# A change to a kernel

A Trainium2 kernel in Tile for eight cores. Each change is traced through the code before it is run; then its result is given, and at the end why.

## The inputs

From the reference program:

~~~python
kernel_name = 'mk_seq_postln_d1_jaxref_r8_450cb3'
_drawn_inputs = setup_float32
def setup_float32(seed: int=0):
    np.random.seed(seed)
    _w = jnp.asarray
    def _L0_attn_setup():
        import jax, jax.numpy as jnp
        import numpy as np
        import math
        EMBED_DIM = 128
        NUM_HEADS = 16
        HEAD_DIM = EMBED_DIM // NUM_HEADS
        key = jax.random.key(0)
        ks = jax.random.split(key, 5)
        B, S, D = (2, 256, EMBED_DIM)
        s = 1.0 / math.sqrt(D)
        x = jax.random.normal(ks[0], (B, S, D), dtype=jnp.float32)
        W_qkv = jax.random.normal(ks[1], (3 * D, D), dtype=jnp.float32) * s
        b_qkv = jax.random.normal(ks[2], (3 * D,), dtype=jnp.float32) * 0.01
        W_out = jax.random.normal(ks[3], (D, D), dtype=jnp.float32) * s
        b_out = jax.random.normal(ks[4], (D,), dtype=jnp.float32) * 0.01
        return {'x': x, 'W_qkv': W_qkv, 'b_qkv': b_qkv, 'W_out': W_out, 'b_out': b_out}
    _L0_attn_in = _L0_attn_setup()
    def _L0_ffn_setup():
        import jax, jax.numpy as jnp
        import numpy as np
        TOP_K = 8
        key = jax.random.key(0)
        ks = jax.random.split(key, 6)
        B, S, D, F, E = (2, 128, 128, 64, 64)
        x = jax.random.normal(ks[0], (B, S, D), dtype=jnp.float32)
        centroids = jax.random.normal(ks[1], (E, D), dtype=jnp.float32) * 0.05
        expert_biases = jnp.zeros((E,), dtype=jnp.float32)
        Ws_up = jax.random.normal(ks[2], (D, F), dtype=jnp.float32) / np.sqrt(D)
        Ws_down = jax.random.normal(ks[3], (F, D), dtype=jnp.float32) / np.sqrt(F)
        W_up = jax.random.normal(ks[4], (E, D, F), dtype=jnp.float32) / np.sqrt(D)
        W_down = jax.random.normal(ks[5], (E, F, D), dtype=jnp.float32) / np.sqrt(F)
        return {'x': x, 'centroids': centroids, 'expert_biases': expert_biases, 'Ws_up': Ws_up, 'Ws_down': Ws_down, 'W_up': W_up, 'W_down': W_down}
    _L0_ffn_in = _L0_ffn_setup()
    _d = {'L0_attn_x': _L0_attn_in['x'], 'L0_attn_W_qkv': _L0_attn_in['W_qkv'], 'L0_attn_b_qkv': _L0_attn_in['b_qkv'], 'L0_attn_W_out': _L0_attn_in['W_out'], 'L0_attn_b_out': _L0_attn_in['b_out'], 'L0_ffn_centroids': _L0_ffn_in['centroids'], 'L0_ffn_expert_biases': _L0_ffn_in['expert_biases'], 'L0_ffn_Ws_up': _L0_ffn_in['Ws_up'], 'L0_ffn_Ws_down': _L0_ffn_in['Ws_down'], 'L0_ffn_W_up': _L0_ffn_in['W_up'], 'L0_ffn_W_down': _L0_ffn_in['W_down']}
    _x0 = _d['L0_attn_x']
    _d['L0_attn_x'] = jax.random.normal(jax.random.fold_in(jax.random.key(0), 1), (4, 1024, 128), dtype=_x0.dtype)
    del _x0
    return _d
def setup_float32(seed=0):
    import zlib
    import numpy as np
    out = dict(_drawn_inputs(seed))
    spreads = {'L0_ffn_expert_biases': (0.0, 0.1)}
    factors = {}
    for name, (base, spread) in spreads.items():
        noise = np.random.default_rng([zlib.crc32(name.encode()), seed]).standard_normal(out[name].shape)
        drawn = base * np.exp(spread * noise) if base else spread * noise
        out[name] = jnp.asarray(drawn.astype(out[name].dtype))
    for name, factor in factors.items():
        out[name] = (out[name] * factor).astype(out[name].dtype)
    return out
def setup_inputs():
    return {k: jnp.asarray(v).astype(jnp.bfloat16) for k, v in setup_float32(0).items()}
~~~

## The kernel

This version passes the check below. Parts that the changes do not touch are left out, as marked.

~~~python
from collections import deque
from itertools import chain
import numpy as np
import ml_dtypes
import concourse.bass as bass
import concourse.tile as tile
from concourse import mybir
from concourse.masks import make_identity
BF = mybir.dt.bfloat16
F32 = mybir.dt.float32
ACTF = mybir.ActivationFunctionType
ALU = mybir.AluOpType
AX = mybir.AxisListType
ET = mybir.EngineType
S = 1024
H = 16
E = 64
# ... lines 18 to 30 stand in the diff
TORD = (3, 2, 1, 0)
def input_shard_spec():
    return {"L0_attn_x": (("core_a", "core_b"), None, None)}
def _bf(a):
    return np.asarray(a, dtype=np.float32).astype(ml_dtypes.bfloat16)
def _tables():
    slopes = 2.0 ** (-0.5 * np.arange(H))
    ct = np.zeros((128, 3, 4), np.float32)
    tabs = np.zeros((128, S + NQ + 2 * NB), np.float32)
    u = np.arange(S)
    halves = (((u // 128) * 128).astype(np.float32), (u % 128).astype(np.float32))
    k = np.arange(128)
    d = np.abs(k[:, None] - k[None, :])
    mask = np.zeros((128, H, 128), np.float32)
    for h in range(H):
        t, g = divmod(h, 4)
        b = 32 * g
        v = slopes[h] * np.sqrt(8.0)
        mask[:, h, :] = np.exp(-slopes[h] * d)
        if h < NB:
            tabs[b:b + 8, S + NQ + NB * t + h] = 1.0
        ct[b + 8, 0, t] = 1.0
        ct[b + 8, 1:3, t] = float(_bf(-SHIFT * np.sqrt(8.0)))
        for i in range(3):
            p = float(_bf(v))
            v -= p
            for j in range(2):
                ct[b + 15 + 2 * i + j, 0, t] = p
                tabs[b + 9 + 2 * i + j, :S] = halves[j]
                tabs[b + 15 + 2 * i + j, S:S + NQ] = -halves[j][:NQ]
                for w, sg in ((1, 1.0), (2, -1.0)):
                    ct[b + 9 + 2 * i + j, w, t] = sg * p
    pt = np.zeros((8, 128, 256), np.float32)
    for core in range(8):
        if core % 2 == 0:
            pt[core, :, :128] = np.eye(128)
        else:
            pt[core, :, 128:] = np.eye(128)[:, ::-1]
    return ct, _bf(tabs), _bf(mask), _bf(pt)
# ... lines 70 to 97 left out
def kernel(tc, ins, outs):
# ... lines 99 to 108 left out
    slope_d = nc.inline_tensor(
        np.concatenate([np.tile(slopes[None, :], (128, 1)), ((rows >= 0) & (rows < KD)).astype(np.float32)], axis=1), name="slope_tab"
# ... lines 111 to 121 left out
    ):
        def st(shape, dt, name):
            return cst.tile(shape, dt, name=name)
        xs = st([128, 8, 128], BF, "xs")
        pt = st([128, 256], BF, "pt")
        wq = st([128, 3, 128], BF, "wq")
        idb = st([128, 128], BF, "idb")
        ctab = st([128, 3, 4], F32, "ctab")
        tabs = st([128, S + NQ + 2 * NB], BF, "tabs")
        bcol = st([128, 2], BF, "bcol")
        idpad = st([128, 4, 128], BF, "idpad")
        mask = st([128, H, 128], BF, "mask")
# ... lines 134 to 137 left out
        ebias = st([128, E], BF, "ebias")
        wsu = st([128, 64], BF, "wsu")
        wsd = st([64, 128], BF, "wsd")
        wu = st([128, E, 64], BF, "wu")
        wd = st([128, 32, 128], BF, "wd")
        bq = ins["L0_attn_b_qkv"]
        make_identity(nc, idb[:])
        nc.scalar.dma_start(out=wq[:], in_=ins["L0_attn_W_qkv"].rearrange("(a p) d -> p a d", p=128))
        nc.scalar.dma_start(out=xs[:, 0:4, :], in_=x[0, 0:512].rearrange("(b p) d -> p b d", p=128))
        nc.sync.dma_start(out=pt[:], in_=pt_d[bass.ds(pid, 1)].rearrange("o p f -> (o p) f"))
        nc.scalar.dma_start(out=xs[:, 4:8, :], in_=x[0, 512:1024].rearrange("(b p) d -> p b d", p=128))
# ... lines 149 to 151 left out
        nc.sync.dma_start(out=mask[:], in_=mask_d[:, :].rearrange("p (h q) -> p h q", h=H))
# ... lines 153 to 156 left out
        nc.sync.dma_start(
            out=ebias[:], in_=ins["L0_ffn_expert_biases"].rearrange("(o e) -> o e", o=1).partition_broadcast(128)
        )
        nc.sync.dma_start(out=wsu[:], in_=ins["L0_ffn_Ws_up"][:, :])
        nc.sync.dma_start(out=wsd[:], in_=ins["L0_ffn_Ws_down"][:, :])
        nc.sync.dma_start(out=wu[:], in_=ins["L0_ffn_W_up"].rearrange("e d f -> d e f"))
        nc.sync.dma_start(out=wd[:], in_=ins["L0_ffn_W_down"].rearrange("(i two) f d -> (two f) i d", two=2))
        wpad = st([128, 2, 4, 128], BF, "wpad")
        nc.vector.memset(wpad[:], 0.0)
        nc.vector.memset(idpad[:], 0.0)
        nc.vector.tensor_copy(
            idpad[:].rearrange("p t (g m) -> p (t g) m", m=32)[:, :, 0:8], idb[:].rearrange("p (h m) -> p h m", m=8)
        )
        vaug = st([128, 8, H, 32], BF, "vaug")
        nc.gpsimd.memset(vaug[:, 0:4], 1.0)
        nc.gpsimd.memset(vaug[:, 4:8], 1.0)
        nhalf = st([128, 4], F32, "nhalf")
        nc.gpsimd.memset(nhalf[:], -0.5)
        onev = st([128, 1], BF, "onev")
# ... lines 176 to 183 stand in the diff
        nc.vector.memset(warm[:], 0.0)
        idf = st([128, 128], F32, "idf")
        pf = st([128, 128], F32, "pf")
        cvec = st([128, 3, 4], F32, "cvec")
        xT = st([128, S], BF, "xT")
        qT = st([128, 2, 4, NQ], BF, "qT")
        kT = st([128, 4, S], BF, "kT")
        wvo = st([128, 2, 128], BF, "wvo")
        x1 = st([128, 4, 128], F32, "x1")
        x1T = st([128, NQ], F32, "x1T")
        x1b = st([128, NQ], BF, "x1b")
        cwT = st([64, NQ], BF, "cwT")
        res = st([128, 4, 128], BF, "res")
        sel = st([64, E, 64], BF, "sel")
        cenT = st([128, 64], F32, "cenT")
        biasb = st([128, 128], F32, "biasb")
        cwb = [st([128, 32, n], BF, f"cwb{g}") for g, (_, n) in enumerate(GROUPS[:-1])]
        at = [st([128, n // 128, H, 8], BF, f"at{g}") for g, (_, n) in enumerate(GROUPS)]
        osb_all = st([128, 4, NQ], F32, "osb")
        osb = [osb_all[:, :, c0:c0 + n] for c0, n in GROUPS]
        def s_tile(name):
            return psS.tile([128, 2, 512], F32, name=name, tag="S")
        sus = []
        for g, (c0, n) in enumerate(GROUPS):
            for t in TORD:
                ua = _units(_segments(c0, c0 + n, 4 * t))
                ub = _units(_segments(c0, c0 + n, 4 * t + 2))
                m = max(len(ua), len(ub))
                for i in range(m):
                    sus.append((g, t, [u[i] if i < len(u) else None for u in (ua, ub)], i == 0, i == m - 1))
        first = {}
        lastu = {}
        for i, (g, t, us, _, _) in enumerate(sus):
            for hh in range(2):
                if us[hh] is not None:
                    lastu[(g, t, hh)] = i
        def scores(i):
            g, t, us, _, _ = sus[i]
            tiles = []
            work = [[], []]
            for hh in range(2):
                if us[hh] is None:
                    tiles.append(None)
                    continue
                sp = s_tile("sp")
                tiles.append(sp)
# ... lines 230 to 242 left out
        def exps(i, tiles):
            g, t, us, _, _ = sus[i]
# ... lines 245 to 254 left out
        def masks(i, ps):
            g, t, us, _, _ = sus[i]
# ... lines 257 to 267 left out
        def exact_attention():
# ... lines 269 to 272 left out
            osx = wk.tile([32, H, 128], F32, name="osx", tag="osx", bufs=1)
            with tc.For_i(0, 4) as jj:
                with tc.For_i(0, 4) as t, tc.For_i(0, 4) as gi:
                    qm = wk.tile([128, 128], BF, name="xqm", tag="xqm", bufs=1)
                    nc.vector.tensor_mul(
                        qm[:], qT[:, 0, bass.ds(t, 1), bass.ds(jj * 128, 128)].rearrange("p o q -> p (o q)"),
                        slope[:, bass.ds(gi + H, 1)].broadcast_to([128, 128]),
                    )
                    vt = wk.tile([128, 8, 32], BF, name="xvt", tag="xvt", bufs=1)
                    nc.vector.tensor_copy(vt[:], vaug[:, :, bass.ds(t * 4 + gi, 1), :].rearrange("p k o m -> p k (o m)"))
                    sp = s_tile("xs")
                    for a in range(2):
                        nc.tensor.matmul(
                            sp[:, a, :], lhsT=qm[:], rhs=kT[:, bass.ds(t, 1), a * 512:(a + 1) * 512].rearrange("p o k -> p (o k)"),
                            start=True, stop=True,
                        )
                    sb = wk.tile([128, 2, 512], F32, name="xsb", tag="xsb", bufs=1)
                    nc.vector.scalar_tensor_tensor(
                        sb[:].rearrange("p a n -> p (a n)"), dist[:, bass.ds(896 - jj * 128, 1024)],
                        slope[:, bass.ds(t * 4 + gi, 1)], sp[:].rearrange("p a n -> p (a n)"), op0=ALU.mult, op1=ALU.add,
                    )
                    mx = wk.tile([128, 1], F32, name="xmx", tag="xmx")
                    nc.vector.tensor_reduce(mx[:], sb[:].rearrange("p a n -> p (a n)"), axis=AX.X, op=ALU.max)
                    nc.vector.tensor_scalar(mx[:], mx[:], -1.0 / RT8, None, op0=ALU.mult)
                    p = wk.tile([128, 2, 512], BF, name="p", tag="p", bufs=8)
                    nc.scalar.activation(p[:], sb[:], ACTF.Exp, bias=mx[:], scale=1.0 / RT8)
                    tp = psS.tile([128, 8, 128], BF, name="xtp", tag="S")
                    pk = p[:].rearrange("p a (k n) -> p (a k) n", n=128)
                    for kb in range(8):
                        nc.tensor.transpose(tp[:, kb, :], pk[:, kb, :], idb[:])
                    p2 = wk.tile([128, 8, 128], BF, name="p", tag="p", bufs=8)
                    nc.vector.tensor_copy(p2[:], tp[:])
                    o = psO.tile([32, 128], F32, name="xo", tag="O")
                    for kb in range(8):
                        nc.tensor.matmul(o[:], lhsT=vt[:, kb, :], rhs=p2[:, kb, :], start=kb == 0, stop=kb == 7)
                    nc.vector.tensor_copy(
                        osx[:, bass.ds(t * 4 + gi, 1), :].rearrange("p o q -> p (o q)"), o[:]
                    )
                for e in range(4):
                    nc.vector.tensor_copy(
                        osb_all[32 * e:32 * e + 32, :, bass.ds(jj * 128, 128)],
                        osx[:].rearrange("p (t g) q -> p t g q", g=4)[:, :, e, :],
                    )
            norm_t(0, 2, 4)
            for g in range(len(GROUPS) - 1):
                for _ in fill_post(g):
                    pass
# ... lines 320 to 325 stand in the diff
            c0, n = GROUPS[g]
            if fst:
                oacc[0] = psO.tile([128, n], F32, name="o", tag="O")
            o = oacc[0]
            work = [[], []]
            for hh in range(2):
                if us[hh] is None:
                    continue
                merged = []
                for kb, a, b, kind, off in us[hh][0]:
                    if merged and merged[-1][0] == kb and merged[-1][2] == a:
                        merged[-1][2] = b
                    else:
                        merged.append([kb, a, b, off])
                for mi, (kb, a, b, off) in enumerate(merged):
                    last = lastu[(g, t, hh)] == i and mi == len(merged) - 1
                    for e in range(2):
                        work[hh].append((kb, a, b, off, 2 * hh + e, e, last))
            for j in range(0, max(len(w) for w in work), 2):
                for hh in range(2):
                    for kb, a, b, off, gi, e, last in work[hh][j:j + 2]:
                        key = (g, t, gi)
                        nc.tensor.matmul(
                            o[32 * gi:32 * gi + 32, a - c0:b - c0],
                            lhsT=vaug[:, kb, 4 * t + gi, :], rhs=ps[hh][:, e, off:off + b - a],
                            start=key not in first, stop=last, skip_group_check=True,
# ... lines 352 to 354 left out
            if lst:
                nc.vector.tensor_copy(osb[g][:, t, :], o[:])
        with tc.manual_schedule(engines={ET.PE, ET.Activation, ET.DVE}):
            nc.scalar.activation(warm[:], warm[:], ACTF.Exp)
            wT = psM.tile([128, 3, 128], BF, name="wT", tag="M")
            for a in range(3):
                nc.tensor.transpose(wT[:, a, :], wq[:, a, :], idb[:])
# ... lines 362 to 366 left out
            nc.scalar.copy(wvo[:, 0, :], wT[:, 2, :])
            xps = []
            for half in range(2):
                xp = s_tile("xp")[:, 0, :]
                xps.append(xp)
# ... lines 372 to 420 left out
            def fill_setup():
                ps = psM.tile([128, 512], F32, name="f", tag="M")
                proj_k(TORD[0], 512, ps[:])
                nc.vector.tensor_copy(idf[:], idb[:])
                yield
                ps = psM.tile([128, 512], F32, name="f", tag="M")
                proj_v(1, ps[:])
                yield
                for t in TORD[1:]:
                    ps = psM.tile([128, 512], F32, name="f", tag="M")
                    proj_k(t, 0, ps[:])
                    yield
                    ps = psM.tile([128, 512], F32, name="f", tag="M")
# ... lines 434 to 436 left out
                    yield
                    ps = psM.tile([128, 512], F32, name="f", tag="M")
                    proj_k(t, 512, ps[:])
                    yield
# ... lines 441 to 443 left out
                nc.vector.tensor_add(pf[:], pt[:, 0:128], pt[:, 128:256])
                nc.gpsimd.tensor_copy(sel[:], idb[0:64, 0:64].unsqueeze(2).broadcast_to([64, E, 64]))
                ps = psM.tile([128, 128], BF, name="f", tag="M")
                nc.tensor.transpose(ps[:], wo[:], idb[:])
                nc.vector.tensor_copy(wvo[:, 1, :], ps[:])
                bvr = wk.tile([128, 128], BF, name="bvr", tag="bvr")
                nc.vector.tensor_copy(bvr[:], bvc[:].broadcast_to([128, 128]))
                yield
                ps = psM.tile([128, 128], F32, name="f", tag="M")
                nc.tensor.matmul(ps[:], lhsT=bvr[:], rhs=wvo[:, 1, :], start=True, stop=True)
                nc.vector.tensor_add(biasb[:], ps[:], boutb[:])
                yield
                ps = psM.tile([128, 64], BF, name="f", tag="M")
                nc.tensor.transpose(ps[:], cen[:], idb[0:64, 0:64])
                nc.vector.tensor_copy(cenT[:], ps[:])
                yield
                yield from guard()
            def guard():
                onesb = tabs[:, S + NQ:].rearrange("p (t h) -> p t h", t=2)
                top = wk.tile([NB, 4], F32, name="gtop", tag="gtop")
                for i, sq in enumerate((sqq, sqk[:, :, 0:512], sqk[:, :, 512:1024])):
                    ps = psM.tile([NB, 512], F32, name="f", tag="M")
                    for t in range(2):
                        nc.tensor.matmul(ps[:], lhsT=onesb[:, t, :], rhs=sq[:, t, :], start=t == 0, stop=t == 1)
                    nc.vector.tensor_reduce(top[:, i:i + 1], ps[:], axis=AX.X, op=ALU.max)
                    yield
# ... lines 470 to 491 stand in the diff
                for t in range(ta, tb):
# ... lines 493 to 513 stand in the diff
                    nc.tensor.transpose(aT[:, j, :], at[g][:, j].rearrange("p h m -> p (h m)"), idb[:])
                attT = attT2 if g == 2 else wk.tile([128, nt, 128], BF, name="attT", tag="attT")
                nc.vector.tensor_copy(attT[:], aT[:])
                return attT
            def fill_post(g):
                c0, n = GROUPS[g]
                nt = n // 128
                j0 = c0 // 128
                if g == 2:
                    attT = attT2
                else:
                    attT = yield from pre_post(g)
                    yield
                z = psM.tile([128, nt, 128], F32, name="z", tag="M")
                for j in range(nt):
                    jj = j0 + j
                    nc.tensor.matmul(z[:, j, :], lhsT=pt[:, 0:128], rhs=xs[:, jj, :], start=True, stop=False)
                    nc.tensor.matmul(z[:, j, :], lhsT=pt[:, 128:256], rhs=xs[:, 7 - jj, :], start=False, stop=False)
                    nc.tensor.matmul(z[:, j, :], lhsT=attT[:, j, :], rhs=wvo[:, 1, :], start=False, stop=True)
                zsb = wk.tile([128, nt, 128], F32, name="zsb", tag="zsb")
                nc.vector.tensor_add(zsb[:], z[:], biasb[:].unsqueeze(1).broadcast_to([128, nt, 128]))
                stats = wk.tile([128, nt, 6], F32, name="stats", tag="stats")
                mv = wk.tile([128, nt, 2], F32, name="mv", tag="mv")
                for j in range(nt):
                    nc.vector.bn_stats(stats[:, j, :], zsb[:, j, :])
                    nc.vector.bn_aggr(mv[:, j, :], stats[:, j, :])
                rstd = rstd_of(mv, nt)
                for j in range(nt):
                    nc.vector.tensor_scalar(
                        x1[:, j0 + j, :], zsb[:, j, :], mv[:, j, 0:1], rstd[:, j:j + 1], op0=ALU.subtract, op1=ALU.mult
                    )
                yield 2
                xt = psM.tile([128, nt, 128], F32, name="xt", tag="M")
                for j in range(nt):
                    nc.tensor.transpose(xt[:, j, :], x1[:, j0 + j, :], pf[:])
                nc.vector.tensor_copy(x1T[:, c0:c0 + n], xt[:].rearrange("p j q -> p (j q)"))
                nc.vector.tensor_copy(x1b[:, c0:c0 + n], x1T[:, c0:c0 + n])
                yield
                af = psM.tile([128, nt, E], F32, name="af", tag="M")
                for j in range(nt):
                    nc.tensor.matmul(
                        af[:, j, :], lhsT=x1T[:, c0 + j * 128:c0 + (j + 1) * 128], rhs=cenT[:], start=True, stop=True
                    )
                bi = wk.tile([128, nt, E], F32, name="bi", tag="bi")
                nc.vector.tensor_add(bi[:], af[:], ebias[:].unsqueeze(1).broadcast_to([128, nt, E]))
                top = wk.tile([128, nt, 8], F32, name="top", tag="top")
                rep = wk.tile([128, nt, E], F32, name="rep", tag="rep")
                for j in range(nt):
                    nc.vector.max(top[:, j, :], bi[:, j, :])
                    nc.vector.match_replace(
                        out=rep[:, j, :], in_to_replace=top[:, j, :], in_values=bi[:, j, :], imm_value=-3.0e38
                    )
                msk = wk.tile([128, nt, E], F32, name="msk", tag="msk")
                nc.vector.tensor_tensor(msk[:], rep[:], bi[:], op=ALU.not_equal)
                yield
                sg = wk.tile([128, nt, E], F32, name="sg", tag="sg")
                nc.scalar.activation(sg[:], af[:], ACTF.Tanh, scale=0.5)
                w2 = wk.tile([128, nt, E], F32, name="w2", tag="w2")
                nc.vector.tensor_scalar(sg[:], sg[:], 0.5, 0.5, op0=ALU.mult, op1=ALU.add)
                nc.vector.tensor_mul(w2[:], sg[:], msk[:])
                sm = wk.tile([128, nt, 1], F32, name="sm", tag="sm")
                nc.vector.tensor_reduce(sm[:], w2[:], axis=AX.X, op=ALU.add)
                nc.vector.tensor_scalar(sm[:], sm[:], 1e-8, None, op0=ALU.add)
                nc.vector.reciprocal(sm[:], sm[:])
                cw = wk.tile([128, nt, E], BF, name="cw", tag="cw")
                nc.vector.tensor_mul(cw[:], w2[:], sm[:].broadcast_to([128, nt, E]))
                yield 2
                cT = psM.tile([64, nt, 128], BF, name="cT", tag="M")
                for j in range(nt):
                    nc.tensor.transpose(cT[:, j, :], cw[:, j, :], idb[:])
                nc.vector.tensor_copy(cwT[:, c0:c0 + n], cT[:].rearrange("p j q -> p (j q)"))
                if g == 0:
                    spread(g)
                yield
            def spread(g):
                    c0, n = GROUPS[g]
                    nc.sync.dma_start(out=cw_d[g][:, :, :].rearrange("two i n -> i two n"), in_=cwT[:, c0:c0 + n])
                    for e2 in range(2):
                        nc.sync.dma_start(
                            out=cwb[g][64 * e2:64 * e2 + 64].rearrange("p i n -> p (i n)"),
                            in_=cw_d[g][e2].rearrange("i n -> (i n)").unsqueeze(0).partition_broadcast(64),
                        )
            def rstd_of(mv, nt):
                vpe = wk.tile([128, nt], F32, name="vpe", tag="vpe")
                nc.vector.tensor_scalar(vpe[:], mv[:, :, 1], 1e-5, None, op0=ALU.add)
                rstd = wk.tile([128, nt], F32, name="rstd", tag="rstd")
                nc.gpsimd.tensor_tensor(rstd[:], vpe[:], nhalf[:, 0:nt], op=ALU.pow)
                return rstd
            fill = fill_setup()
            pend = deque()
            def retire():
# ... lines 605 to 611 stand in the diff
                return iter(())
            more = None
            for i in range(len(sus)):
                ps = exps(i, tiles)
                if len(pend) == 2:
                    fill = chain(fill, retire())
# ... lines 618 to 712 stand in the diff
                    nc.tensor.transpose(dt[:, j, :], ds[:, j * 128:(j + 1) * 128], idf[:])
                yield from norm_out(dt, c0 // 128, n // 128)
                send(g)
                yield
            def open_b(shs):
                dn = psM.tile([128, 1, 128], F32, name="dnb", tag="M")
# ... lines 719 to 774 stand in the diff
                ev, (c0, n) = every[k], GROUPS[k]
                cc.remote_dma_broadcast_einops(
                    ev[:], res[:].rearrange("p j d -> p (j d)")[:, c0:c0 + n],
                    remote_sem=cc.sems[k], repeat="R p f -> S p R f",
                )
            def store(cc, k):
                ev, (c0, n) = every[k], GROUPS[k]
                cc.wait_inc(cc.sems[k], 16, acquire=[ev[:]])
                for j in range(n // 128):
                    jj = c0 // 128 + j
                    for hf in range(2):
                        dj = jj if hf == 0 else 3 - jj
# ... lines 787 to 793 stand in the diff
~~~

## The check

Each version is built for the chip and then run in the instruction-level simulator with its race detector on. The run must end, and the outputs must be finite and agree with the reference within bounds. A version can fail by a data race, a semaphore race, a deadlock, NaN or inf, wrong values, a read of memory that it has not written, or a refusal by the build. The simulator fills memory that was never written with NaN and refuses most reads of bytes that still belong to an earlier tile. Tile gives a tile its slot at its first write; tiles of one tag take their slots in the order in which the code first writes them, while other ready work may be reordered; a deadlock over slots is found when the kernel is built.

## Change 1, to the kernel above

~~~diff
--- before.py
+++ after.py
@@ -18,13 +18,13 @@
 NQ = 512
 GROUPS = [(0, 256), (256, 128), (384, 128)]
 NA = 384
-MOE_ORDER = {ET.Activation}
+MOE_ORDER = {ET.PE, ET.Activation, ET.DVE}
 KD = 9
 KF = 21
 RT8 = float(np.sqrt(8.0))
 SHIFT = 16.0
 SMAX = 96.0
-DEN_LO = float(np.exp(-8.0 - SHIFT))
+RDEN_HI = float(np.exp(8.0 + SHIFT))
 DEN_HI = float(np.exp(80.0))
 DIST = [(SMAX + 8.0 + 24.0) * 2.0 ** (0.5 * h) for h in range(H)]
 NB = 6
@@ -176,8 +176,12 @@
         nc.gpsimd.memset(onev[:], 1.0)
         attT2 = st([128, 1, 128], BF, "attT2")
         okn = st([NB, 1], BF, "okn")
-        dens = st([128, 4, H, 1], F32, "dens")
-        flag = st([1, 1], mybir.dt.int32, "flag")
+        dens = st([128, 2, 4, H, 1], F32, "dens")
+        lim = st([1, 128], F32, "lim")
+        nc.gpsimd.memset(lim[:, 64:128], RDEN_HI)
+        onef = st([128, 1], F32, "onef")
+        nc.gpsimd.memset(onef[:], 1.0)
+        flagi = st([1, 1], mybir.dt.int32, "flagi")
         sqq = st([128, 2, NQ], BF, "sqq")
         sqk = st([128, 2, S], BF, "sqk")
         warm = st([1, 8], F32, "warm")
@@ -320,6 +324,78 @@
             norm_t(2, 1, 4)
             for _ in pre_post(2):
                 pass
+        def norm_out(dn, j0, nt):
+            stats = wk.tile([128, nt, 6], F32, name="stats2", tag="stats2")
+            mv = wk.tile([128, nt, 2], F32, name="mv2", tag="mv2")
+            for j in range(nt):
+                nc.vector.bn_stats(stats[:, j, :], dn[:, j, :])
+                nc.vector.bn_aggr(mv[:, j, :], stats[:, j, :])
+            rstd = rstd_of(mv, nt)
+            yield
+            for j in range(nt):
+                nc.vector.tensor_scalar(
+                    res[:, j0 + j, :], dn[:, j, :], mv[:, j, 0:1], rstd[:, j:j + 1], op0=ALU.subtract, op1=ALU.mult
+                )
+        lastg = len(GROUPS) - 1
+        mu = [(g, u) for g, (_, n) in enumerate(GROUPS) for u in range(n // 32)]
+        dn_a = [None]
+        dn_b = {}
+        def shared(g0, c0, n, shs=None):
+            sh = s_tile("sh")[0:64, 0, 0:n]
+            nc.tensor.matmul(sh, lhsT=wsu[:], rhs=x1b[:, c0:c0 + n], start=True, stop=True)
+            if shs is None:
+                shs = wk.tile([64, n], BF, name=f"shs{g0}", tag=f"shs{g0}", bufs=1)
+            nc.scalar.activation(shs[:], sh, ACTF.Silu)
+            return shs
+        def up(k, hs=None):
+            g, u = mu[k]
+            c0, n = GROUPS[g]
+            npu = 1024 // n
+            uv = s_tile("up")[:].rearrange("p a b -> p (a b)").rearrange("p (i n) -> p i n", n=n)
+            for i in range(npu):
+                pr = u * npu + i
+                nc.tensor.matmul(
+                    uv[:, i, :], lhsT=wu[:, 2 * pr:2 * pr + 2, :].rearrange("p e f -> p (e f)"),
+                    rhs=x1b[:, c0:c0 + n], start=True, stop=True,
+                )
+            if hs is None:
+                hs = wk.tile([128, npu, n], BF, name="hs", tag="hs", bufs=5)
+            nc.scalar.activation(hs[:], uv, ACTF.Silu)
+            return hs
+        def gate(k, hs, gs=None):
+            g, u = mu[k]
+            c0, n = GROUPS[g]
+            npu = 1024 // n
+            if gs is None:
+                gs = wk.tile([128, npu, n], BF, name="gs", tag="gs", bufs=4)
+            if g < len(cwb):
+                nc.vector.tensor_mul(gs[:], hs[:], cwb[g][:, u * npu:(u + 1) * npu, :])
+            else:
+                bv = s_tile("bc")[:].rearrange("p a b -> p (a b)").rearrange("p (i n) -> p i n", n=n)
+                for i in range(npu):
+                    pr = u * npu + i
+                    nc.tensor.matmul(
+                        bv[:, i, :], lhsT=sel[:, 2 * pr:2 * pr + 2, :].rearrange("p e f -> p (e f)"),
+                        rhs=cwT[:, c0:c0 + n], start=True, stop=True,
+                    )
+                nc.vector.tensor_mul(gs[:], hs[:], bv)
+            return gs
+        def down(k, gs):
+            g, u = mu[k]
+            c0, n = GROUPS[g]
+            npu = 1024 // n
+            for i in range(npu):
+                pr = u * npu + i
+                if c0 < NA:
+                    nc.tensor.matmul(
+                        dn_a[0][:, c0:c0 + n], lhsT=wd[:, pr, :], rhs=gs[:, i, :], start=False, stop=(pr == 31),
+                        skip_group_check=True,
+                    )
+                else:
+                    nc.tensor.matmul(
+                        dn_b[0][:, 0, :], lhsT=gs[:, i, :], rhs=wd[:, pr, :], start=False, stop=(pr == 31),
+                        skip_group_check=True,
+                    )
         oacc = {}
         def pvs(i, ps):
             g, t, us, fst, lst = sus[i]
@@ -470,22 +546,20 @@
                 nc.vector.tensor_max(top[:, 1:2], top[:, 1:2], top[:, 2:3])
                 nc.vector.tensor_mul(top[:, 3:4], top[:, 0:1], top[:, 1:2])
                 nc.vector.tensor_scalar(okn[:], top[:, 3:4], 8.0 * SMAX * SMAX, None, op0=ALU.is_le)
+                yield
+                ps = psM.tile([1, 1], F32, name="f", tag="M")
+                nc.tensor.matmul(ps[:], lhsT=okn[:], rhs=onev[0:NB], start=True, stop=True)
+                nc.vector.tensor_scalar(lim[:, 0:64], ps[:].broadcast_to([1, 64]), float(NB), DEN_HI, op0=ALU.is_equal, op1=ALU.mult)
+                yield
             def check():
-                dv = dens[:].rearrange("p j h o -> p (j h o)")
-                lo = wk.tile([128, 4 * H], F32, name="lo", tag="lo", bufs=1)
-                nc.vector.tensor_scalar(lo[:], dv, DEN_LO, None, op0=ALU.is_ge)
-                both = wk.tile([128, 4 * H], F32, name="both", tag="both", bufs=1)
-                cnt = wk.tile([128, 1], F32, name="cnt", tag="cnt", bufs=1)
+                ps = s_tile("f")[0:1, 0, 0:128]
+                nc.tensor.matmul(ps, lhsT=onef[:], rhs=dens[:].rearrange("p w j h o -> p (w j h o)"), start=True, stop=True)
+                yield
+                junk = wk.tile([1, 128], F32, name="junk", tag="junk", bufs=1)
                 nc.vector.scalar_tensor_tensor(
-                    both[:], dv, DEN_HI, lo[:], op0=ALU.is_le, op1=ALU.mult, accum_out=cnt[:]
-                )
-                cntb = wk.tile([128, 1], BF, name="cntb", tag="cntb", bufs=1)
-                nc.vector.tensor_copy(cntb[:], cnt[:])
-                ps = psM.tile([1, 1], F32, name="f", tag="M")
-                nc.tensor.matmul(ps[:], lhsT=okn[:], rhs=onev[0:NB], start=True, stop=False)
-                nc.tensor.matmul(ps[:], lhsT=cntb[:], rhs=onev[:], start=False, stop=True)
-                nc.vector.tensor_copy(flag[:], ps[:])
-            def norm_t(g, ta, tb):
+                    junk[:], ps, 1.0, lim[:], op0=ALU.mult, op1=ALU.is_le, accum_out=flagi[:]
+                )
+            def norm_t(g, ta, tb, check_it=False):
                 nt = GROUPS[g][1] // 128
                 m = tb - ta
                 ot = psM.tile([128, nt, m, 128], F32, name="ot", tag="M")
@@ -493,21 +567,22 @@
                     for j in range(nt):
                         nc.tensor.transpose(ot[:, j, t - ta, :], osb[g][:, t, j * 128:(j + 1) * 128], idf[:])
                 ov = ot[:].rearrange("p j t (g m) -> p j (t g) m", m=32)
-                rden = wk.tile([128, nt, 4 * m, 1], F32, name="rden", tag="rden")
-                nc.vector.reciprocal(rden[:], ov[:, :, :, 8:9])
                 j0 = GROUPS[g][0] // 128
-                nc.vector.tensor_copy(dens[:, j0:j0 + nt, 4 * ta:4 * tb, :], ov[:, :, :, 8:9])
+                rden = dens[:, 1, j0:j0 + nt, 4 * ta:4 * tb, :]
+                nc.vector.reciprocal(rden, ov[:, :, :, 8:9])
+                nc.vector.tensor_copy(dens[:, 0, j0:j0 + nt, 4 * ta:4 * tb, :], ov[:, :, :, 8:9])
+                chk = check() if check_it else iter(())
+                next(chk, None)
                 nc.vector.tensor_mul(
-                    at[g][:, :, 4 * ta:4 * tb, :], ov[:, :, :, 0:8], rden[:].broadcast_to([128, nt, 4 * m, 8])
-                )
+                    at[g][:, :, 4 * ta:4 * tb, :], ov[:, :, :, 0:8], rden.broadcast_to([128, nt, 4 * m, 8])
+                )
+                next(chk, None)
             def norm_step(g, t):
                 norm_t(g, t, 4)
                 yield
             def pre_post(g):
                 nt = GROUPS[g][1] // 128
-                norm_t(g, 0, {0: 2, 1: 4, 2: 1}[g])
-                if g == 2:
-                    check()
+                norm_t(g, 0, {0: 2, 1: 4, 2: 1}[g], g == 2)
                 yield 1
                 aT = psM.tile([128, nt, 128], BF, name="aT", tag="M")
                 for j in range(nt):
@@ -605,7 +680,7 @@
                 i, ps = pend.popleft()
                 pvs(i, ps)
                 g, t, _, _, lst = sus[i]
-                if lst and (g, t) in ((0, 2), (2, 1)):
+                if lst and (g, t) == (0, 2):
                     return norm_step(g, t)
                 if lst and t == TORD[-1] and g < 2:
                     return fill_post(g)
@@ -618,95 +693,34 @@
                 more = next(fill, None) if more != 2 else 1
                 if i + 1 < len(sus):
                     tiles = scores(i + 1)
-                if more == 1:
+                if more == 1 or (more is None and sus[i][0] == 2):
                     more = next(fill, None)
                 masks(i, ps)
                 pend.append((i, ps))
-            while pend:
-                fill = chain(fill, retire())
             for _ in fill:
                 pass
+            for _ in retire():
+                pass
+            norm_t(2, 1, 4)
+            retire()
+            ahead = [up(0), up(1)]
             for _ in pre_post(2):
                 pass
-            fill = fill_post(2)
-        safe = nc.values_load(flag[:], min_val=0, max_val=128 * 4 * H + NB)
-        with tc.If(safe < 128 * 4 * H + NB, preferred_fallthrough_block=False):
+            shs = shared("a", 0, NA)
+            gated = [gate(k, ahead[k]) for k in range(2)]
+        safe = nc.values_load(flagi[:], min_val=0, max_val=128)
+        with tc.If(safe < 128, preferred_fallthrough_block=False):
             exact_attention()
+            for k in range(2):
+                up(k, ahead[k])
+                gate(k, ahead[k], gated[k])
+            shared("a", 0, NA, shs)
         with tc.manual_schedule(engines=MOE_ORDER):
             spread(1)
-            def norm_out(dn, j0, nt):
-                stats = wk.tile([128, nt, 6], F32, name="stats2", tag="stats2")
-                mv = wk.tile([128, nt, 2], F32, name="mv2", tag="mv2")
-                for j in range(nt):
-                    nc.vector.bn_stats(stats[:, j, :], dn[:, j, :])
-                    nc.vector.bn_aggr(mv[:, j, :], stats[:, j, :])
-                rstd = rstd_of(mv, nt)
-                yield
-                for j in range(nt):
-                    nc.vector.tensor_scalar(
-                        res[:, j0 + j, :], dn[:, j, :], mv[:, j, 0:1], rstd[:, j:j + 1], op0=ALU.subtract, op1=ALU.mult
-                    )
-            lastg = len(GROUPS) - 1
-            mu = [(0, u) for u in range(8)] + [(1, 0), (1, 1)] + [(2, u) for u in range(4)] + [(1, 2), (1, 3)]
-            dn_a = psO.tile([128, NA], F32, name="dna", tag="O")
-            dn_b = {}
-            def shared(g0, c0, n):
-                sh = s_tile("sh")[0:64, 0, 0:n]
-                nc.tensor.matmul(sh, lhsT=wsu[:], rhs=x1b[:, c0:c0 + n], start=True, stop=True)
-                shs = wk.tile([64, n], BF, name=f"shs{g0}", tag=f"shs{g0}", bufs=1)
-                nc.scalar.activation(shs[:], sh, ACTF.Silu)
-                return shs
-            def up(k):
-                g, u = mu[k]
-                c0, n = GROUPS[g]
-                npu = 1024 // n
-                uv = s_tile("up")[:].rearrange("p a b -> p (a b)").rearrange("p (i n) -> p i n", n=n)
-                for i in range(npu):
-                    pr = u * npu + i
-                    nc.tensor.matmul(
-                        uv[:, i, :], lhsT=wu[:, 2 * pr:2 * pr + 2, :].rearrange("p e f -> p (e f)"),
-                        rhs=x1b[:, c0:c0 + n], start=True, stop=True,
-                    )
-                hs = wk.tile([128, npu, n], BF, name="hs", tag="hs", bufs=5)
-                nc.scalar.activation(hs[:], uv, ACTF.Silu)
-                return hs
-            def gate(k, hs):
-                g, u = mu[k]
-                c0, n = GROUPS[g]
-                npu = 1024 // n
-                gs = wk.tile([128, npu, n], BF, name="gs", tag="gs", bufs=4)
-                if g < len(cwb):
-                    nc.vector.tensor_mul(gs[:], hs[:], cwb[g][:, u * npu:(u + 1) * npu, :])
-                else:
-                    bv = s_tile("bc")[:].rearrange("p a b -> p (a b)").rearrange("p (i n) -> p i n", n=n)
-                    for i in range(npu):
-                        pr = u * npu + i
-                        nc.tensor.matmul(
-                            bv[:, i, :], lhsT=sel[:, 2 * pr:2 * pr + 2, :].rearrange("p e f -> p (e f)"),
-                            rhs=cwT[:, c0:c0 + n], start=True, stop=True,
-                        )
-                    nc.vector.tensor_mul(gs[:], hs[:], bv)
-                return gs
-            def down(k, gs):
-                g, u = mu[k]
-                c0, n = GROUPS[g]
-                npu = 1024 // n
-                for i in range(npu):
-                    pr = u * npu + i
-                    if c0 < NA:
-                        nc.tensor.matmul(
-                            dn_a[:, c0:c0 + n], lhsT=wd[:, pr, :], rhs=gs[:, i, :], start=False, stop=(pr == 31),
-                            skip_group_check=True,
-                        )
-                    else:
-                        nc.tensor.matmul(
-                            dn_b[0][:, 0, :], lhsT=gs[:, i, :], rhs=wd[:, pr, :], start=False, stop=(pr == 31),
-                            skip_group_check=True,
-                        )
             def fill_out(g):
                 c0, n = GROUPS[g]
                 ds = wk.tile([128, n], F32, name="dsa", tag="dsa", bufs=2)
-                nc.vector.tensor_add(ds[:], dn_a[:, c0:c0 + n], x1T[:, c0:c0 + n])
+                nc.vector.tensor_add(ds[:], dn_a[0][:, c0:c0 + n], x1T[:, c0:c0 + n])
                 yield
                 dt = s_tile("dta")[:, 0, 0:n].rearrange("p (j d) -> p j d", d=128)
                 for j in range(n // 128):
@@ -719,56 +733,129 @@
                 nc.tensor.matmul(dn[:, 0, :], lhsT=pf[:], rhs=x1[:, NA // 128, :], start=True, stop=False, skip_group_check=True)
                 nc.tensor.matmul(dn[:, 0, :], lhsT=shs[:], rhs=wsd[:], start=False, stop=False, skip_group_check=True)
                 dn_b[0] = dn
-            def moe(fill):
-                hold = 0
-                def step():
-                    nonlocal hold
-                    if hold:
-                        hold = 0
-                    else:
-                        with tc.high_priority():
-                            hold = next(fill, None) == 2
-                hs = deque([up(0)])
-                step()
-                hs.append(up(1))
-                step()
-                shs = shared("a", 0, NA)
-                outs_ = iter(())
-                prev = deque()
-                left = [sum(1 for m in mu if m[0] == g) for g in range(len(GROUPS))]
+            def post_b():
+                c0, n = GROUPS[2]
+                j = c0 // 128
+                z = psM.tile([128, 1, 128], F32, name="z", tag="M")
+                nc.tensor.matmul(z[:, 0, :], lhsT=pt[:, 0:128], rhs=xs[:, j, :], start=True, stop=False)
+                nc.tensor.matmul(z[:, 0, :], lhsT=pt[:, 128:256], rhs=xs[:, 7 - j, :], start=False, stop=False)
+                nc.tensor.matmul(z[:, 0, :], lhsT=attT2[:, 0, :], rhs=wvo[:, 1, :], start=False, stop=True)
+                zsb = wk.tile([128, 128], F32, name="zsb", tag="zsb")
+                nc.vector.tensor_add(zsb[:], z[:, 0, :], biasb[:])
+                stats = wk.tile([128, 6], F32, name="stats", tag="stats")
+                mv = wk.tile([128, 1, 2], F32, name="mv", tag="mv")
+                nc.vector.bn_stats(stats[:], zsb[:])
+                nc.vector.bn_aggr(mv[:, 0, :], stats[:])
+                rstd = rstd_of(mv, 1)
+                yield
+                nc.vector.tensor_scalar(
+                    x1[:, j, :], zsb[:], mv[:, 0, 0:1], rstd[:, 0:1], op0=ALU.subtract, op1=ALU.mult
+                )
+                yield
+                xt = psM.tile([128, 128], F32, name="xt", tag="M")
+                nc.tensor.transpose(xt[:], x1[:, j, :], pf[:])
+                yield
+                nc.vector.tensor_copy(x1T[:, c0:c0 + n], xt[:])
+                nc.scalar.copy(x1b[:, c0:c0 + n], xt[:])
+                yield
+                af = psM.tile([128, E], F32, name="af", tag="M")
+                nc.tensor.matmul(af[:], lhsT=x1T[:, c0:c0 + n], rhs=cenT[:], start=True, stop=True)
+                yield
+                bi = wk.tile([128, E], F32, name="bi", tag="bi")
+                nc.vector.tensor_add(bi[:], af[:], ebias[:])
+                sg = wk.tile([128, E], F32, name="sg", tag="sg")
+                nc.scalar.activation(sg[:], af[:], ACTF.Tanh, scale=0.5)
+                top = wk.tile([128, 8], F32, name="top", tag="top")
+                rep = wk.tile([128, E], F32, name="rep", tag="rep")
+                nc.vector.max(top[:], bi[:])
+                nc.vector.match_replace(out=rep[:], in_to_replace=top[:], in_values=bi[:], imm_value=-3.0e38)
+                msk = wk.tile([128, E], F32, name="msk", tag="msk")
+                nc.vector.tensor_tensor(msk[:], rep[:], bi[:], op=ALU.not_equal)
+                yield
+                nc.vector.tensor_scalar(sg[:], sg[:], 0.5, 0.5, op0=ALU.mult, op1=ALU.add)
+                w2 = wk.tile([128, E], F32, name="w2", tag="w2")
+                sm = wk.tile([128, 1], F32, name="sm", tag="sm")
+                nc.vector.scalar_tensor_tensor(
+                    w2[:], sg[:], 1.0, msk[:], op0=ALU.mult, op1=ALU.mult, accum_out=sm[:]
+                )
+                nc.vector.tensor_scalar(sm[:], sm[:], 1e-8, None, op0=ALU.add)
+                nc.vector.reciprocal(sm[:], sm[:])
+                cw = wk.tile([128, E], BF, name="cw", tag="cw")
+                nc.vector.tensor_scalar(cw[:], w2[:], sm[:, 0:1], None, op0=ALU.mult)
+                yield
+                cT = psM.tile([64, 128], BF, name="cT", tag="M")
+                nc.tensor.transpose(cT[:], cw[:], idb[:])
+                yield
+                nc.vector.tensor_copy(cwT[:, c0:c0 + n], cT[:])
+                yield
+            def moe():
+                hs = deque()
+                gs = dict(enumerate(gated))
+                outs_ = deque()
+                nu = len(mu)
+                left = [n // 32 for _, n in GROUPS]
+                post = post_b()
                 def fill_out_b():
                     yield from norm_out(dn_b[0], NA // 128, 1)
                     send(lastg)
                     yield
-                def finish():
-                    nonlocal outs_
-                    k, gs = prev.popleft()
-                    down(k, gs)
-                    g = mu[k][0]
-                    left[g] -= 1
-                    if left[g] == 0:
-                        outs_ = chain(outs_, fill_out_b() if g == lastg else fill_out(g))
-                for k in range(len(mu)):
-                    step()
-                    if k == 0:
-                        nc.tensor.matmul(dn_a[:], lhsT=wsd[:], rhs=shs[:], start=True, stop=False, skip_group_check=True)
-                    if len(prev) == 2:
-                        finish()
-                    if k + 2 < len(mu):
-                        if mu[k + 2] == (lastg, 0):
-                            shb = shared("b", NA, NQ - NA)
-                        hs.append(up(k + 2))
+                def u():
+                    k = nu - left_up[0]
+                    if k < nu:
+                        hs.append(up(k))
+                        left_up[0] -= 1
+                def g():
+                    k = len(gs)
+                    gs[k] = gate(k, hs.popleft())
+                def d(k):
+                    down(k, gs[k])
+                    gr = mu[k][0]
+                    left[gr] -= 1
+                    if left[gr] == 0:
+                        outs_.append(fill_out_b() if gr == lastg else fill_out(gr))
+                def p():
+                    next(post, None)
+                def o():
+                    for it in list(outs_):
+                        if next(it, 0) == 0:
+                            outs_.remove(it)
+                left_up = [nu - 2]
+                p()
+                u()
+                dn_a[0] = psO.tile([128, NA], F32, name="dna", tag="O")
+                nc.tensor.matmul(dn_a[0][:], lhsT=wsd[:], rhs=shs[:], start=True, stop=False, skip_group_check=True)
+                d(0)
+                p()
+                d(1)
+                u()
+                p()
+                g()
+                p()
+                u()
+                d(2)
+                p()
+                g()
+                p()
+                d(3)
+                u()
+                g()
+                p()
+                d(4)
+                u()
+                p()
+                g()
+                p()
+                shb = shared("b", NA, NQ - NA)
+                for k in range(6, nu):
+                    d(k - 1)
+                    u()
                     if mu[k] == (lastg, 0):
-                        for _ in fill:
-                            pass
                         open_b(shb)
-                    gs = gate(k, hs.popleft())
-                    next(outs_, None)
-                    prev.append((k, gs))
-                while prev:
-                    finish()
-                for _ in outs_:
-                    pass
+                    g()
+                    o()
+                d(nu - 1)
+                while outs_:
+                    o()
             every = [st([128, 8, n], BF, f"every{g}") for g, (_, n) in enumerate(GROUPS)]
             o4 = out.rearrange("(b) (hf j p) d -> p b hf j d", hf=2, p=128)
             def send(k):
@@ -787,7 +874,7 @@
                         src = ev[:, :, j * 128:(j + 1) * 128].rearrange("p (b hf) d -> p b hf d", hf=2)
                         (nc.sync if hf == 0 else nc.scalar).dma_start(out=o4[:, :, hf, dj, :], in_=src[:, :, hf, :])
             with tc.collective(replica_groups=[list(range(8))], shared_outs=[e[:] for e in every], sems=3) as cc:
-                moe(fill)
+                moe()
                 store(cc, 0)
                 store(cc, 2)
                 store(cc, 1)
~~~

### Trace

1. The diff, hunk by hunk.
 - Constants: `MOE_ORDER` gains PE and DVE; `DEN_LO` becomes `RDEN_HI`.
 - Constant tiles: `dens` becomes [128,2,4,16,1]; `lim` [1,128], `onef` and int32 `flagi` are new; `flag` goes.
 - Constants aside, `norm_out`, `shared`, `up`, `gate` and `down` move ahead of the first block, `shared`, `up` and `gate` with optional output tiles; `dn_a` becomes a list cell; `mu` is in plain group order.
 - `guard` adds a [1,1] tile of tag M and writes `lim[:, 0:64]`; `check` is one matmul into tag S plus one DVE count into `flagi`.
 - `norm_t` keeps reciprocals in `dens[:, 1]` and may run `check` inside.
 - `retire` and the drain: `norm_t(2,1,4)` is placed by hand; `up(0)`, `up(1)`, `shared` and two gates precede the If, which recomputes them.
 - `post_b` replaces `fill_post(2)`; `moe` is an explicit order.

2. Is all of `dens` written before `check` reads it? Group 0 fills j=0,1 through `norm_t(0,2,4)` and `norm_t(0,0,2)`; group 1 fills j=2 through `norm_t(1,0,4)`; group 2 fills j=3 through `norm_t(2,1,4)` and then `norm_t(2,0,1,True)`, whose reciprocal and copy stand before `next(chk, None)`. Both w halves are covered, 2·4·16 = 128 columns.

3. Is `osb[2]` ready for `norm_t(2,1,4)`? After the loop `pend` holds two entries. `for _ in retire()` pops the second last, and the last entry is of t=0 because `TORD` ends in 0. Every t=3,2,1 result has therefore been copied. The second `retire()` copies t=0 before `pre_post(2)`. Its unused return is harmless, as g=2 matches neither generator case.

4. Does the count mean what the If expects? `lim[:, 0:64]` is `(ps == 6) * exp(80)`, finite in fp32, and a gpsimd memset fills 64:128 with exp(24). The row is ones-transposed times `dens`: 64 sums of denominators, then 64 sums of reciprocals. With a denominator near exp(-15), 128 reciprocals sum to about exp(19.9), under the limit. The old count used `accum_out` with op1 mult and expected 64 per partition, so the accumulation adds; 128 passes give 128, the If's constant.

5. Is `accum_out=flagi[:]` legal as int32? The old code counted into fp32 `cnt` and converted afterwards. The Trainium skill (DVE: scalar operands, raw-bit mode, write accounting) states that an accumulator read fails a type check at compile time on int32 tensors. Whether this builder's `scalar_tensor_tensor` accumulator goes through that check is not settled by the printed lines. A count up to 128 would convert exactly. This remains an open risk of a build refusal.

6. Are the other new operands legal? `ps` of `check` is in PSUM and `lim` in SBUF, so there is one PSUM tensor input. `ps[:].broadcast_to([1, 64])` is a step-0 read. The [1,128] output fits one bank. `onef` and `dens` are both fp32. In `post_b`, `accum_out=sm[:]` is fp32. These close.

7. Do the early MoE parts have inputs? `up(0)` and `up(1)` read `x1b[:, 0:256]`, and `shared` reads 0:384. `for _ in fill` drains `fill_post(0)` and `fill_post(1)` first. `gate` reads `cwb[0]`, filled by `spread(0)` inside `fill_post(0)`. In the If, `exact_attention` redoes those, then the same `hs`, `gs` and `shs` tiles are rewritten, so later readers see either version.

8. `moe` by hand, nu = 16, `left_up` = 14.
 - First trip: `u()` gives k=2; `d(0)`, `d(1)` follow the `start=True` matmul into `dn_a`, columns 0:384 of one bank. `g()` takes `len(gs)` = 2.
 - The prologue reaches up 6, gate 5, down 4, and `p()` runs nine times. The ninth step copies `cwT`, so nothing of `post_b` is left out. Its `x1b` copy is the fourth step, ahead of `shared("b")`.
 - k=6: d(5), up 7, gate 6. k=8: d(7) brings `left[0]` to 0 and queues `fill_out(0)`. k=11 issues up 12, the first of group 2, after `x1b` is complete. k=12: d(11) queues `fill_out(1)`, `open_b`, gate 12. k=13: d(12) finds `dn_b[0]`.
 - Last trip, k=15: `nu - left_up[0]` is 16, so no up. d(15) queues `fill_out_b`; the while drains it. A plain yield returns None, not 0, so `o` removes only ended generators.

9. Can slots lock now that PE, ACT and DVE are fixed? Trouble needs a tile whose reader is emitted after the writer that wants its slot.
 - `gs`, 4 buffers: gate 2 comes after d(0) and d(1), and at most two or so are live. `hs`, 5 buffers: at most three.
 - Tag M: z is read in step 1, xt in step 4, af in step 6, cT in step 9, each before the next M tile; `dnb` is opened after them and no M tile follows.
 - Tag S: `up`, `sh`, `bc` are read within their call. `dta` lives from one `o` to the next: group 1's from k=13 to k=14, across up 15 and bc 14. The old order had the same span, group 0's `dta` across up 13 and bc 11, so three overlapping S tiles are an already required capacity. The pool size is in left-out lines.

10. PSUM collisions: step 4 of `post_b` reads `xt` by DVE and ACT, and step 6 reads `af` by both. Colliding reads matter on hardware by the Trainium skill's PSUM page; Tile serializes same-bank pairs of two engines in a tensor. `dn_a` read by DVE beside later `down` writes is ordered the same way.

11. Sends and semaphores: sends now go 0, 1, 2 while stores stay 0, 2, 1. Each uses its own `cc.sems[k]` and every send precedes the stores, so no wait depends on a later send. `spread(1)` reads `cwT[:, 256:384]`, disjoint from the columns `post_b` writes.

12. Weighing: data flow, slot order and indices close. The riskiest access is `accum_out=flagi[:]`; the value is right, and only a dtype refusal at build could end it. That refusal is stated for accumulator reads in general but not shown for this path. The forecast leans to a pass, with a build refusal as the main alternative.

Verdict before the run: it passes the check (chance of passing: 62 in 100).

### Result

The version passed the check.

## Why change 1 passed

A near version deadlocked:

~~~text
concourse.bass_interp.DeadlockException: Deadlock detected!
Tile f_1461 (needed by I-1462, InstMatmult from kernel.py::555) is waiting for a slot of tag 'M' of pool 'psM' (bufs=1); all of that tag's slots are held by ot_1457.
If the tiles on a line above must be live at the same time, raise bufs= for their tag or give some of them another tag.
Core 0, ins I-1464, InstTensorScalarPtr from kernel.py::557 deadlocked waiting for instruction I-1462, InstMatmult from kernel.py::555 to complete in instruction I-1464
Core 0, ins I-1465, InstTensorTensor from kernel.py::574 deadlocked waiting for instruction I-1464, InstTensorScalarPtr from kernel.py::557 to start in instruction I-1465
[cut]
~~~

From that version to this one (the hunks that bear on the fault; 9 others are left out):

~~~diff
--- before.py
+++ after.py
@@ -552,9 +553,10 @@
                 yield
             def check():
-                ps = psM.tile([1, 128], F32, name="f", tag="M")
-                nc.tensor.matmul(ps[:], lhsT=onef[:], rhs=dens[:].rearrange("p w j h o -> p (w j h o)"), start=True, stop=True)
+                ps = s_tile("f")[0:1, 0, 0:128]
+                nc.tensor.matmul(ps, lhsT=onef[:], rhs=dens[:].rearrange("p w j h o -> p (w j h o)"), start=True, stop=True)
+                yield
                 junk = wk.tile([1, 128], F32, name="junk", tag="junk", bufs=1)
                 nc.vector.scalar_tensor_tensor(
-                    junk[:], ps[:], 1.0, lim[:], op0=ALU.mult, op1=ALU.is_le, accum_out=flagi[:]
+                    junk[:], ps, 1.0, lim[:], op0=ALU.mult, op1=ALU.is_le, accum_out=flagi[:]
                 )
             def norm_t(g, ta, tb, check_it=False):
@@ -570,9 +572,10 @@
                 nc.vector.reciprocal(rden, ov[:, :, :, 8:9])
                 nc.vector.tensor_copy(dens[:, 0, j0:j0 + nt, 4 * ta:4 * tb, :], ov[:, :, :, 8:9])
-                if check_it:
-                    check()
+                chk = check() if check_it else iter(())
+                next(chk, None)
                 nc.vector.tensor_mul(
                     at[g][:, :, 4 * ta:4 * tb, :], ov[:, :, :, 0:8], rden.broadcast_to([128, nt, 4 * m, 8])
                 )
+                next(chk, None)
             def norm_step(g, t):
                 norm_t(g, t, 4)
~~~

The place most likely to break is the `check()` call inside `norm_t`. There `ot`, a tile of tag M, is still needed by the later `nc.vector.tensor_mul(at[g]...)`, which reads `ov`. The near version took the check's result from `psM.tile([1, 128], F32, name="f", tag="M")` and called `check()` before that multiply.

Its message says that `psM` has `bufs=1`, that `f_1461`, needed by matmul I-1462, waits for a slot of tag M, and that `ot_1457` holds it. I-1464, a `TensorScalarPtr` from line 557, is the count by the line numbers of the hunk, and it waits for the matmul. I-1465, a `TensorTensor` from line 574, is the multiply that is the last reader of `ot`, and it waits behind I-1464. The DVE order, which the first block kept as written before this change too, closes the cycle.

The rule, from the message and the code: in an engine order kept as written, a new tile of a one-slot tag must not be needed before the held tile's last reader.

This version takes `ps = s_tile("f")[0:1, 0, 0:128]`, tag S, so the check needs no M slot while `ot` lives. The added `yield` also puts the count after the multiply. In the original kernel `check()` took an M tile too, but only after `norm_t` had returned.

The trace in hindsight. The forecast was right, but no step closed the deciding risk. Step 9 lists tag M only for `post_b` ("each before the next M tile") and `dnb`, and omits `ot` against the check's tile; step 1 had noted "one matmul into tag S" without drawing the conclusion. Step 8 holds: recounted, `p()` runs nine times and the `x1b` copy is the fourth step, ahead of `shared("b")`. Step 9's S capacity rested on left-out lines, and its "three overlapping S tiles are an already required capacity" does not follow, since by its own words `up` and `bc` are each read within their call. The pass settles step 5's doubt for this builder: int32 `accum_out=flagi[:]` is accepted, although the skill page says accumulator reads reject int32; nothing about the chip follows.

To carry over. When a check is moved between a PSUM tile's first and last reader under a fixed engine order, see whether its own tile takes the same tag, and how many slots that tag has.
